# A change to a kernel

A Trainium2 kernel in raw Bass. Each change is traced through the code before it is run; then its result is given, and at the end why.

## The inputs

The reference program's inputs, by name, type and shape:

~~~text
L0_attn_a_x: float32 [16, 512, 128]
L0_attn_a_Wqk: float32 [128, 256]
L0_attn_a_bqk: float32 [256]
L0_attn_a_Wv: float32 [128, 128]
L0_attn_a_bv: float32 [128]
L0_attn_a_Wn: float32 [128, 16]
L0_attn_a_bn: float32 [16]
L0_attn_a_Wo: float32 [128, 128]
L0_attn_a_bo: float32 [128]
L0_attn_b_wq: float32 [128, 128]
L0_attn_b_bq: float32 [128]
L0_attn_b_wk: float32 [128, 128]
L0_attn_b_bk: float32 [128]
L0_attn_b_wv: float32 [128, 128]
L0_attn_b_bv: float32 [128]
L0_attn_b_wo: float32 [128, 128]
L0_attn_b_bo: float32 [128]
L0_ffn_router_w: float32 [128, 16]
L0_ffn_gate_w: float32 [16, 128, 128]
L0_ffn_up_w: float32 [16, 128, 128]
L0_ffn_down_w: float32 [16, 128, 128]
~~~

## The kernel

This version passes the check below. Parts that the changes do not touch are left out, as marked.

~~~python
from contextlib import ExitStack
import concourse.bass as bass
from concourse import mybir
F32 = mybir.dt.float32
BF16 = mybir.dt.bfloat16
I32 = mybir.dt.int32
U32 = mybir.dt.uint32
ALU = mybir.AluOpType
ACT = mybir.ActivationFunctionType
AX = mybir.AxisListType
P = 128
D = 128
H = 16
DH = D // H
GH = 4
NG = H // GH
E = 16
K = 2
B = 16
SEQ = 512
TB = SEQ // P
T = B * SEQ
NT = T // P
# ... lines 24 to 36 left out
TOPU = 6
QG = P // NG
# ... lines 39 to 44 stand in the diff
CALLS = B + 3
LNMAX = -(-K * CAP // UR)
def build(nc, w, out):
    ctx = ExitStack()
    with ctx:
        def sb(name, shape, dt=F32):
            return ctx.enter_context(nc.sbuf_tensor(name, shape, dt))
        def pb(name):
            return ctx.enter_context(nc.psum_tensor(name, [P, 512], F32))
        def sem(name):
            return ctx.enter_context(nc.semaphore(name))
# ... lines 56 to 58 left out
        sent = sb("sent", [P, NT * K])
# ... lines 60 to 70 left out
        a_wo = sb("a_wo", [P, D])
        b_wq = sb("b_wq", [P, D])
# ... lines 73 to 81 stand in the diff
        ones = sb("ones", [P, P])
        zeros = sb("zeros", [P, UT * D])
        onesb = sb("onesb", [P, P], BF16)
        before = sb("before", [P, P], BF16)
        causal = sb("causal", [P, P])
        block8 = sb("block8", [P, P])
        headpos = sb("headpos", [P, H, DH])
        headof = sb("headof", [P, H])
        inturn = sb("inturn", [P, GH])
# ... lines 91 to 110 left out
        xna = sb("xna", [P, TB, D])
        xnT = sb("xnT", [P, SEQ])
        xnf = [sb(f"xnf{h}", [P, TB, D]) for h in range(2)]
        xfT = sb("xfT", [P, SEQ])
# ... lines 115 to 161 left out
        apart = [sb(f"apart{h}", [P, GH, SEQ]) for h in range(2)]
# ... lines 163 to 166 left out
        hid = [sb(f"hid{h}", [P, GT, D]) for h in range(2)]
        hidT = [sb(f"hidT{h}", [P, GT, D]) for h in range(2)]
# ... lines 169 to 175 stand in the diff
        VSTEP = D + DH
        stm = [sb(f"stm{h}", [P, D]) for h in range(2)]
        ctxT = sb("ctxT", [P, SEQ])
        smax = [sb(f"smax{h}", [P, TB, H]) for h in range(2)]
        mT = sb("mT", [H, SEQ])
        m8 = sb("m8", [H, SLOTU])
        m8i = sb("m8i", [H, SLOTU], U32)
        m8f = sb("m8f", [H, SLOTU])
        idg = sb("idg", [H, H, SLOTU])
        idc = sb("idc", [P, 1])
        qsel = sb("qsel", [P, P])
# ... lines 187 to 189 left out
        ainv = sb("ainv", [P, 1])
        cxm = sb("cxm", [P, P])
        cwo = sb("cwo", [P, D])
        pair = [ctx.enter_context(nc.psum_tensor(f"pair{i}", [P, 2, 512], F32)) for i in range(RING)]
        bank = [pb(f"bank{i}") for i in range(2)] + [pair[i // 2][:, i % 2, :] for i in range(2 * RING)]
        names = ("w_in w_in2 vm_zero consts1 consts2 consts3 headof_done kbias_done qbias_done ms0 ms1 wnr x_in0 x_in1 bias_added " + " ".join(f"{k}_{n}" for k in ("att", "ffn") for n in "xn_ready tp_done xT_ready".split()) + " stats moments rs rstd_ready "
                 ""
                 "x1_ready logits_done lmax_done lsub_done lexp_done lsum_done linv_done top_done topi_done topf_done oneh_done "
                 "rank_done rkoh_done rk_done ohnew_done ohsum_done keep_done sbase_done soff_done sval_done sgo_done slots_ready "
                 "w_ready sent0 sent1 counts_done tb table_done tables zeroed stored_all "
# ... lines 200 to 206 stand in the diff
        block = ctx.enter_context(nc.Block())
        def tiles_of(b):
# ... lines 209 to 212 left out
        def settle(eng):
            eng.sem_inc(s["settled"], 1)
        AHEAD = 16
        def each_batch(eng, body):
            body(0, 0, 0, last=False)
            with eng.Fori(0, B // 2 - 2) as i:
# ... lines 219 to 224 stand in the diff
            eng.wait_ge(s["tables"], 2 * layer + 1)
            for e in experts:
                row = eng.value_load(tails[0:1, e:e + 1], min_val=0, max_val=DUMMY - UR)
                eng.dma_start(disp[bass.ds(row, UR), :].rearrange("(p a) d -> p (a d)", a=UT),
                              zeros[:, :]).then_inc(s["zeroed"], 16)
        @block.sync
        def _(sp):
            for h in range(2):
                sp.sem_inc(s[f"y_out{h}"], AHEAD)
            for dst, src in ((a_wq[:, :], w["a_Wqk"][:, 0:D]), (a_wk[:, :], w["a_Wqk"][:, D:2 * D]),
# ... lines 235 to 243 left out
                sp.dma_start(dst, src).then_inc(s["w_in"], 16)
# ... lines 245 to 251 left out
            for dst, src in ((gu_w[:, :, 0:D], w["f_gate"].rearrange("e d h -> d e h")),
                             (gu_w[:, :, D:2 * D], w["f_up"].rearrange("e d h -> d e h")),
                             (dn_w[:, :, :], w["f_down"].rearrange("e d h -> d e h")),
                             (b_wq[:, :], w["b_wqT"]), (b_wk[:, :], w["b_wkT"]),
# ... lines 256 to 263 stand in the diff
                for h in range(2):
                    x_ahead(i, h)
# ... lines 266 to 268 left out
            def experts(layer):
# ... lines 270 to 272 left out
                for h in range(2):
                    sp.wait_ge(s[f"sent{h}"], 16 * TB * K * (B // 2) * (layer + 1))
# ... lines 275 to 310 left out
        def _(pool):
            pool.sem_inc(s["xnf_free"], 2)
# ... lines 313 to 339 left out
            pool.affine_select(out=bv, in_=bv, compare_op=ALU.is_ge, fill=0.0, base=0,
                               pattern=[[-DH, H], [0, DH]], channel_multiplier=1).then_inc(s["ms1"], 1)
# ... lines 342 to 353 left out
            def send(g, i, h):
                pool.wait_ge(s["slots_ready"], g + 1)
                settle(pool)
                for j in range(TB):
                    for k in range(K):
                        pool.indirect_dma_start(
# ... lines 360 to 365 stand in the diff
                pool.wait_ge(s["slg_ready"], g + 1)
                settle(pool)
# ... lines 368 to 375 left out
            def add_bias(b, g, row):
# ... lines 377 to 379 left out
                pool.tensor_tensor(xb, xb, row[:, :].unsqueeze(1).to_broadcast([P, TB, D]), ALU.add).then_inc(s["bias_added"], 1)
            pool.wait_ge(s["w_in"], 16 * 13)
            def masked_v(b, h, c, first=False):
                pool.wait_ge(s["tok_ready"], 2 * b + 2)
                if not first:
                    pool.wait_ge(s["pv_done"], (b - 1) * UA + GH * (c + 1))
                settle(pool)
                dst = vm[:, c, :].rearrange("p (j x) -> p j x", x=VSTEP)[:, :, 0:D].rearrange(
                    "p j (g y) -> p j g y", y=GH * DH)[:, :, :, 0:DH]
                src = toks[h][:, c, D:2 * D].rearrange("p (g j d) -> p j g d", g=NG, j=GH)
                pool.tensor_copy(dst, src).then_inc(s["vm_ready"], 1)
            def attention_a(b, u, h, last=True, next=True, fetch=True):
                if next:
                    for c in range(TB - 1):
                        masked_v(b + 1, 1 - h, c)
# ... lines 395 to 400 stand in the diff
            for c in range(TB):
# ... lines 402 to 408 stand in the diff
            fetch(1, 1)
            fetched(0, 1)
            def selected_rows(b):
# ... lines 412 to 430 stand in the diff
                for h in range(2):
                    fetch(2 * i + h + 1 + B, 1 - h)
                    fetched(i + B // 2, h)
            fetch(2 * B - 1, 1)
# ... lines 435 to 437 left out
        def _(act):
            act.sem_inc(s["hidT_ready"], 1)
            act.wait_ge(s["w_in"], 16 * 13)
            act.activation(a_wnr[:, :].rearrange("p (h d) -> p h d", h=H),
                           a_wn[:, :].unsqueeze(2).to_broadcast([P, H, DH]), ACT.Copy).then_inc(s["wnr"], 1)
            act.activation(cols[:, 2:3], cols[:, 5:6], ACT.Copy, scale=-1.0).then_inc(s["wnr"], 1)
            act.wait_ge(s["wnr"], 2)
# ... lines 445 to 459 stand in the diff
            act.wait_ge(s["kbias_done"], 1)
            def front_a(b, h):
                turned(b, "att", xnT, bank[3])
                act.wait_ge(s["n_done"], b + 1)
                act.activation(einv[:, :], bank[3][:, :], ACT.Exp, bias=cols[:, 2:3], scale=-1.0).then_inc(s["einv_ready"], 1)
                act.wait_ge(s["k_done"], b + 1)
                for j in range(GH):
                    last = act.activation(apart[h][:, j, :], bank[3][:, :], ACT.Identity, bias=kbias[:, j:j + 1],
                                          scale=inturn[:, j:j + 1])
                last.then_inc(s["kT_ready"], 1)
            def context_a(b):
                act.wait_ge(s["pv_done"], b * UA + UA)
                act.activation(ctxT[:, :], bank[1][:, :], ACT.Copy).then_inc(s["ctxT_ready"], 1)
# ... lines 473 to 490 left out
            def experts(layer):
                base = layer * GROUPS
                def xT(g, h):
                    act.wait_ge(s["xe_tp"], g + 1 + base)
                    act.activation(xeT[h][:, :, :].rearrange("p j d -> p (j d)"), bank[0][:, :], ACT.Copy).then_inc(s["xeT_ready"], 1)
# ... lines 496 to 501 left out
                def hT(g, h):
                    act.wait_ge(s["hid_tp"], g + 1 + base)
                    act.activation(hidT[h][:, :, :].rearrange("p j d -> p (j d)"), bank[1][:, :], ACT.Copy).then_inc(s["hidT_ready"], 1)
# ... lines 505 to 519 left out
                silu(GROUPS - 1, 1)
# ... lines 521 to 536 stand in the diff
                               accum_out=asum[:, 0:1]).then_inc(s["aexp_done"], 1)
            def largest(b):
                act.wait_ge(s["mT_done"], b + 1)
                act.activation(mT[:, :], bank[0][0:H, :], ACT.Copy, scale=SCALE).then_inc(s["mTs_done"], 1)
# ... lines 541 to 572 stand in the diff
            apply_norm(B - 1, 2 * B - 1, xnf[1], "ffn", 0, B + 2 + CALLS)
            finish(B - 1)
            experts(1)
        @block.vector
        def _(dve):
            dve.sem_inc(s["y_ready"], 1)
            dve.sem_inc(s["rk_done"], 1)
            dve.wait_ge(s["consts2"], 1)
            dve.tensor_reduce(headof[:, :], headpos[:, :, :], AX.X, ALU.add).then_inc(s["headof_done"], 1)
            dve.wait_ge(s["headof_done"], 1)
            dve.tensor_reduce(inturn[:, :], headof[:, :].rearrange("p (g j) -> p j g", j=GH), AX.X,
                              ALU.add).then_inc(s["consts3"], 1)
            dve.wait_ge(s["consts3"], 1)
            dve.wait_ge(s["w_in"], 16 * 13)
            dve.tensor_scalar(kbias[:, :], inturn[:, :], cols[:, 1:2], None, ALU.mult).then_inc(s["kbias_done"], 1)
# ... lines 588 to 593 left out
            def row_moments(call, W):
                dve.wait_ge(s["stats"], call + 1)
# ... lines 596 to 599 left out
                dve.wait_ge(s["moments"], call + 1)
                dve.tensor_scalar(lnv[:, 0:W], mv[:, 0:W, 1], EPS, None, ALU.add).then_inc(s["rs"], 1)
                dve.tensor_scalar(lnh[:, 0:W], mv[:, 0:W, 1], EPS, -0.5, ALU.add, ALU.mult)
                dve.wait_ge(s["rs"], call * 11 + 1)
                dve.tensor_scalar(lny[0][:, 0:W].bitcast(I32), lnv[:, 0:W].bitcast(I32), -0.5, float(0x5f3759df),
                                  ALU.mult, ALU.add).then_inc(s["rs"], 1)
            def newton(call, W, steps):
                for r in steps:
                    y, z = lny[r % 2], (lny[1 - r % 2] if r < 2 else rstd)
                    dve.wait_ge(s["rs"], call * 11 + 2 + 3 * r)
                    dve.tensor_tensor(lnt[:, 0:W], y[:, 0:W], y[:, 0:W], ALU.mult).then_inc(s["rs"], 1)
                    dve.wait_ge(s["rs"], call * 11 + 3 + 3 * r)
                    dve.tensor_tensor(lnu[:, 0:W], lnt[:, 0:W], lnh[:, 0:W], ALU.mult).then_inc(s["rs"], 1)
                    dve.wait_ge(s["rs"], call * 11 + 4 + 3 * r)
                    dve.scalar_tensor_tensor(out=z[:, 0:W], in0=lnu[:, 0:W], scalar=1.5, in1=y[:, 0:W],
                                             op0=ALU.add, op1=ALU.mult).then_inc(s["rs"], 1)
            def row_shift(call, W):
                dve.wait_ge(s["rs"], call * 11 + 11)
                dve.scalar_tensor_tensor(out=nmr[:, 0:W], in0=mv[:, 0:W, 0], scalar=-1.0, in1=rstd[:, 0:W],
                                         op0=ALU.mult, op1=ALU.mult).then_inc(s["rstd_ready"], 1)
# ... lines 620 to 632 left out
            def route_max(g, at):
                lg = at[:, 0:TB * E].rearrange("p (t e) -> p t e", e=E)
                dve.wait_ge(s["logits_done"], g + 1)
                dve.tensor_reduce(lmax[:, :], lg, AX.X, ALU.max).then_inc(s["lmax_done"], 1)
                dve.wait_ge(s["lmax_done"], g + 1)
                dve.tensor_tensor(lsub[:, :, :], lg, lmax[:, :].unsqueeze(2).to_broadcast([P, TB, E]),
                                  ALU.subtract).then_inc(s["lsub_done"], 1)
            def route_top(g):
                dve.wait_ge(s["lexp_done"], g + 1)
                settle(dve)
                for j in range(TB):
                    last = dve.max(top8[:, j, :], lexp[:, j, :])
                last.then_inc(s["top_done"], 1)
                dve.tensor_reduce(lsum[:, :], lexp[:, :, :], AX.X, ALU.add).then_inc(s["lsum_done"], 1)
                dve.wait_ge(s["top_done"], g + 1)
                settle(dve)
                for j in range(TB):
                    last = dve.max_index(top8i[:, j, :], top8[:, j, :], lexp[:, j, :])
                last.then_inc(s["topi_done"], 1)
                dve.wait_ge(s["lsum_done"], g + 1)
                dve.reciprocal(linv[:, :], lsum[:, :]).then_inc(s["linv_done"], 1)
                dve.wait_ge(s["topi_done"], g + 1)
                dve.tensor_copy(topf[:, :, :], top8i[:, :, 0:K]).then_inc(s["topf_done"], 1)
                dve.wait_ge(s["linv_done"], g + 1)
                dve.tensor_tensor(topw[:, :, :], top8[:, :, 0:K], linv[:, :].unsqueeze(2).to_broadcast([P, TB, K]), ALU.mult)
                dve.wait_ge(s["topf_done"], g + 1)
                for k in range(K):
                    last = dve.tensor_tensor(oneh[:, :, k, :], eiota[:, :].unsqueeze(1).to_broadcast([P, TB, E]),
                                             topf[:, :, k:k + 1].to_broadcast([P, TB, E]), ALU.is_equal)
                last.then_inc(s["oneh_done"], 1)
                dve.wait_ge(s["oneh_done"], g + 1)
                dve.tensor_reduce(ohnew[:, :], oneh[:, :, :, :].rearrange("p t k e -> p (k e) t"), AX.X,
                                  ALU.add).then_inc(s["ohnew_done"], 1)
                dve.tensor_scalar(sbase[:, :, :], topf[:, :, :], float(SPAN), None, ALU.mult).then_inc(s["sbase_done"], 1)
            def route_rows(b, g, h, at):
# ... lines 668 to 673 left out
                dve.tensor_reduce(rank[:, :, :].rearrange("p t k -> p (t k)"), rkoh[:, :, :], AX.X, ALU.add).then_inc(s["rk_done"], 1)
# ... lines 675 to 828 left out
            def add_choice(b, h, k, done):
                for j in range(TB):
                    xb = xs[:, b * TB + j, :]
                    last = dve.scalar_tensor_tensor(out=xb, in0=yg[h][:, K * j + k, :],
                                                    scalar=wts[:, bass.ds((b * TB + j) * K + k, 1)], in1=xb,
                                                    op0=ALU.mult, op1=ALU.add)
# ... lines 835 to 840 left out
                add_choice(b, h, 1, s["combined"])
# ... lines 842 to 859 stand in the diff
                dve.max(m8[:, :], mT[:, :]).then_inc(s["m8_done"], 1)
                dve.wait_ge(s["m8_done"], b + 1)
                settle(dve)
                dve.max_index(m8i[:, :], m8[:, :], mT[:, :]).then_inc(s["m8i_done"], 1)
                dve.wait_ge(s["m8i_done"], b + 1)
                dve.tensor_copy(m8f[:, 0:TOPU], m8i[:, 0:TOPU]).then_inc(s["m8f_done"], 1)
                dve.wait_ge(s["m8f_done"], b + 1)
                dve.tensor_tensor(idg[:, :, :], headrow[:, :, :], m8f[:, :].unsqueeze(1).to_broadcast([H, H, SLOTU]),
                                  ALU.mult).then_inc(s["idg_done"], 1)
            def selections(b):
                dve.wait_ge(s["idx_done"], b + 1)
                dve.tensor_copy(idc[:, :], bank[1][:, P:P + 1]).then_inc(s["idc_done"], 1)
                dve.tensor_tensor(selT[:, :, :], bank[1][:, 0:P].unsqueeze(1).to_broadcast([P, TB, P]),
# ... lines 873 to 880 stand in the diff
                dve.wait_ge(s["amax_done"], b + 1)
                dve.tensor_scalar(aneg[:, :], amax[:, :], -SCALE, None, ALU.mult).then_inc(s["aneg_done"], 1)
            def context(b):
                dve.wait_ge(s["aexp_done"], b + 1)
                dve.reciprocal(ainv[:, :], asum[:, :]).then_inc(s["ainv_done"], 1)
                dve.wait_ge(s["cx_done"], b + 1)
                dve.tensor_tensor(cxm[:, :], bank[1][:, 0:P], block8[:, :], ALU.mult).then_inc(s["cx_ready"], 1)
# ... lines 888 to 938 stand in the diff
            dve.wait_ge(s["combined"], 1)
# ... lines 940 to 950 stand in the diff
            selected_q(b)
# ... lines 952 to 955 left out
            norm(B + 2 + CALLS, b)
            route_max(b + B, bank[1])
            route_top(b + B)
# ... lines 959 to 973 left out
        def _(pe):
            def turn(n, kind, src, dst=bank[0]):
                pe.wait_ge(s[kind + "_xn_ready"], n + 1)
                for j in range(TB):
                    last = pe.transpose(dst[:, j * P:(j + 1) * P], src[:, j, :], ident[:, :])
                last.then_inc(s[kind + "_tp_done"], 1)
            def logits(g, lg):
                pe.wait_ge(s["ffn_xT_ready"], g + 1)
                for j in range(TB):
                    last = pe.matmul(lg[:, j * E:(j + 1) * E], xfT[:, j * P:(j + 1) * P], rt_w[:, :], start=True, stop=True)
                last.then_inc(s["logits_done"], 1)
            def ranks(g, lg):
                pe.wait_ge(s["oneh_done"], g + 1)
                KE = K * E
                rk = lg[:, P:2 * P]
                pe.matmul(rk.rearrange("p (t n) -> p t n", n=KE), onesb[:, :],
                          ohsum[:, :].unsqueeze(1).to_broadcast([P, TB, KE]), start=True, stop=False)
                for j in range(TB - 1):
                    pe.matmul(lg[:, P + (j + 1) * KE:2 * P].rearrange("p (t n) -> p t n", n=KE), onesb[:, :],
                              oneh[:, j, :, :].rearrange("p k e -> p (k e)").unsqueeze(1).to_broadcast([P, TB - 1 - j, KE]),
                              start=False, stop=False)
                pe.matmul(rk, before[:, :], oneh[:, :, :, :].rearrange("p t k e -> p (t k e)"), start=False,
                          stop=True).then_inc(s["rank_done"], 1)
# ... lines 997 to 999 left out
            def project_nq(b, first=False):
                pe.wait_ge(s["att_xT_ready"], b + 1)
                pe.matmul(bank[3][:, :], a_wnr[:, :], xnT[:, :], start=True, stop=True).then_inc(s["n_done"], 1)
                if not first:
                    pe.wait_ge(s["rk_done"], b - 1)
                pe.matmul(bank[0][:, :], a_wq[:, :], xnT[:, :], start=True, stop=True).then_inc(s["q_done"], 1)
            def project_k(b):
                pe.wait_ge(s["einv_ready"], b + 1)
                pe.matmul(bank[3][:, :], a_wk[:, :], xnT[:, :], start=True, stop=True).then_inc(s["k_done"], 1)
# ... lines 1009 to 1018 left out
            def scores_a(b, h, m, first):
# ... lines 1020 to 1022 left out
                for j in range(GH):
                    for q in range(2):
                        at = slice(QG * (g + q), QG * (g + q + 1))
# ... lines 1026 to 1036 left out
            def values(b, h, m):
# ... lines 1038 to 1044 left out
                for j in range(GH):
                    for q in range(2):
                        at = QG * (g + q)
# ... lines 1048 to 1052 left out
            def out_a(b):
                pe.wait_ge(s["ctxT_ready"], b + 1)
                pe.wait_ge(s["rk_done"], b + 1)
# ... lines 1056 to 1099 left out
            ranks(b, bank[0])
# ... lines 1101 to 1105 left out
                    last = pe.matmul(bank[1][0:1, n * UNITS:(n + 1) * UNITS], src[:, 0:1], ident[:, 0:UNITS], start=True, stop=True)
                last.then_inc(s["table_done"], 1)
# ... lines 1108 to 1114 stand in the diff
                        last = pe.transpose(bank[0][:, j * P:(j + 1) * P], xe[r][:, j, :], ident[:, :])
                    last.then_inc(s["xe_tp"], 1)
# ... lines 1117 to 1167 left out
            def project_q(n):
                pe.wait_ge(s["att_xT_ready"], n + B + 1)
                pe.matmul(bank[0][:, :], b_wq[:, :], xnT[:, :], start=True, stop=True).then_inc(s["bproj_done"], 1)
            def project_k(n):
                pe.wait_ge(s["qm_ready"], n + 1)
                pe.matmul(bank[0][:, :], b_wk[:, :], xnT[:, :], start=True, stop=True).then_inc(s["bproj_done"], 1)
            def project_tokens(n, half):
                if half:
                    pe.wait_ge(s["btok_ready"], 2 * n + 1)
                else:
                    pe.wait_ge(s["bkT_ready"], n + 1)
                for j in range(2):
                    t = 2 * half + j
                    last = pe.matmul(bank[0][:, j * 2 * D:(j + 1) * 2 * D], xnT[:, t * P:(t + 1) * P], b_wqv[:, :],
                                     start=True, stop=True)
# ... lines 1183 to 1199 stand in the diff
            def spread_indices(b):
                pe.wait_ge(s["idg_done"], b + 1)
                idr = idg[:, :, :].rearrange("h a u -> h (a u)")
                pe.matmul(bank[1][:, 0:P], ones[0:H, :], idr, start=True, stop=True)
                pe.matmul(bank[1][:, P:P + 1], idr, ones[0:H, 0:1], start=True, stop=True).then_inc(s["idx_done"], 1)
            def select_q(b, h):
                pe.wait_ge(s["sel_done"], b + 1)
                pe.wait_ge(s["btok_ready"], 2 * b + 2)
                for t in range(TB):
                    last = pe.matmul(bank[1][:, 0:P], toks[h][:, t, 0:D], selT[:, t, :], start=(t == 0), stop=(t == TB - 1))
# ... lines 1210 to 1216 stand in the diff
                    last = pe.transpose(bank[1][:, t * P:(t + 1) * P], aexp[:, t * P:(t + 1) * P], ident[:, :])
                last.then_inc(s["aeT_done"], 1)
            def context(b, h):
                pe.wait_ge(s["aeT_ready"], b + 1)
                for t in range(TB):
                    last = pe.matmul(bank[1][:, 0:P], toks[h][:, t, D:2 * D], aexpT[:, t * P:(t + 1) * P], start=(t == 0), stop=(t == TB - 1))
                last.then_inc(s["cx_done"], 1)
            def context_out(b):
                pe.wait_ge(s["cx_ready"], b + 1)
                pe.matmul(bank[1][:, 0:D], cxm[:, :], b_wo[:, :], start=True, stop=True).then_inc(s["cw_done"], 1)
            def scatter_context(b):
                pe.wait_ge(s["selrow_done"], b + 1)
                pe.wait_ge(s["cw_ready"], b + 1)
# ... lines 1230 to 1281 stand in the diff
            turn_exp(b)
            context(b, 1)
            context_out(b)
            scatter_context(b)
            turn(b + B, "ffn", xnf[1])
            logits(b + B, bank[1])
            ranks(b + B, bank[1])
# ... lines 1289 to 1310 left out
~~~

## The check

Each version is built for the chip and then run in the instruction-level simulator with its race detector on. The run must end, and the outputs must be finite and agree with the reference within bounds. A version can fail by a data race, a semaphore race, a deadlock, NaN or inf, wrong values, a read of memory that it has not written, or a refusal by the build. The simulator fills memory that was never written with NaN and refuses most reads of bytes that still belong to an earlier tile.

## Change 1, to the kernel above

~~~diff
--- before.py
+++ after.py
@@ -39,6 +39,8 @@
 UA = TB * NG
 RING = 3
 PAIRS = TB * H // 2
+HALF = SEQ // 2
+LOWEST = -3.0e38
 SLOTU = 8
 EPS = 1e-5
 SCALE = float(DH) ** -0.5
@@ -73,9 +75,8 @@
         b_wk = sb("b_wk", [P, D])
         b_wqv = sb("b_wqv", [P, 2 * D])
         b_wo = sb("b_wo", [P, D])
-        cols = sb("cols", [P, 6])
+        cols = sb("cols", [P, 7])
         a_kvb = sb("a_kvb", [P, 2 * D])
-        b_qvb = sb("b_qvb", [P, 2 * D])
         a_bo = sb("a_bo", [P, D])
         b_bo = sb("b_bo", [P, D])
         ident = sb("ident", [P, P])
@@ -169,7 +170,10 @@
         ye = [sb(f"ye{h}", [P, GT, D]) for h in range(2)]
         einv = sb("einv", [P, SEQ])
         qTs = [sb(f"qT{h}", [P, SEQ]) for h in range(2)]
-        kTs = [sb(f"kT{h}", [P, SEQ]) for h in range(2)]
+        kTs = [sb(f"kT{h}", [P, SEQ + HALF]) for h in range(2)]
+        rel = [sb(f"rel{n}", [P, 2, HALF]) for n in range(RING)]
+        voutb = sb("voutb", [P, D])
+        vbias = sb("vbias", [P, P])
         pT = [sb(f"pT{n}", [P, GH, P]) for n in range(4)]
         selT, sel, aexp, aexpT = pT[0], *(t[:, :, :].rearrange("p a b -> p (a b)") for t in pT[1:])
         toks = [sb(f"tok{h}", [P, TB, 2 * D]) for h in range(2)]
@@ -200,7 +204,7 @@
                  "xe_in0 xe_in1 xe_tp xeT_ready gu_done silu_done hid_done hid_tp hidT_ready y_done y_ready xe_in2 xe_in3 y_out0 y_out1 "
                  "slg_ready got0 got1 comb0 combined "
                  "n_done q_done k_done kv_done einv_ready qT_ready kT_ready tok_ready vm_ready pv_done sc_done pT_ready state_done stm_ready ctxT_ready o_done "
-                 "bproj_done tokproj_done btok_ready qm_ready bkT_ready selrow_done bsc_done bmax_done mT_done mTs_done m8_done m8i_done m8f_done idg_done "
+                 "bproj_done tokproj_done btok_ready qm_ready bkT_ready selrow_done bsc_done relu_done bmax_done kdiff_done vbias_done vout_done voutb_done mT_done mTs_done m8_done m8i_done m8f_done idg_done "
                  "idx_done idc_done sel_done qsel_done qsel_ready att_done amax_done aneg_done aexp_done aeT_done aeT_ready cx_done cx_ready "
                  "cw_done ainv_done cw_ready bo_done x_out settled xnf_free fetched")
         s = {n: sem(n) for n in names.split()}
@@ -219,6 +223,14 @@
                 body(2 * i + 1, i, 1)
                 body(2 * i + 2, i + 1, 0)
             body(B - 3, B // 2 - 2, 1)
+            body(B - 2, B // 2 - 1, 0, fetch=False)
+            body(B - 1, B // 2 - 1, 1, next=False, fetch=False)
+        def each_batch_b(eng, body):
+            body(0, 0, 0, last=False, before=False)
+            body(1, 0, 1, before=False)
+            with eng.Fori(0, B // 2 - 2) as i:
+                body(2 * i + 2, i + 1, 0)
+                body(2 * i + 3, i + 1, 1)
             body(B - 2, B // 2 - 1, 0, fetch=False)
             body(B - 1, B // 2 - 1, 1, next=False, fetch=False)
         def clear_tails(eng, layer, experts):
@@ -256,8 +268,7 @@
                              (b_wqv[:, 0:D], w["b_wqT"]), (b_wqv[:, D:2 * D], w["b_wvT"]), (b_wo[:, :], w["b_woT"]),
                              (cols[:, 3:4], w["b_bq"].rearrange("(p a) -> p a", a=1)),
                              (cols[:, 4:5], w["b_bk"].rearrange("(p a) -> p a", a=1)),
-                             (b_qvb[:, 0:D], w["b_bq"].rearrange("(a n) -> a n", a=1).to_broadcast([P, D])),
-                             (b_qvb[:, D:2 * D], w["b_bv"].rearrange("(a n) -> a n", a=1).to_broadcast([P, D])),
+                             (cols[:, 6:7], w["b_bv"].rearrange("(p a) -> p a", a=1)),
                              (b_bo[:, :], w["b_bo"].rearrange("(a n) -> a n", a=1).to_broadcast([P, D]))):
                 sp.dma_start(dst, src).then_inc(s["w_in2"], 16)
             with sp.Fori(1, B // 2 - 1) as i:
@@ -360,6 +371,7 @@
                             out=disp, out_offset=bass.IndirectOffsetOnAxis(ap=sli[h][:, K * j + k:K * j + k + 1], axis=0),
                             in_=xnf[h][:, j, :], in_offset=None, bounds_check=DUMMY - 1, oob_is_err=False,
                         ).then_inc(s[f"sent{h}"], 16)
+            def sent(i, h):
                 pool.wait_ge(s[f"sent{h}"], (i + 1) * 16 * TB * K)
                 pool.sem_inc(s["xnf_free"], 1)
             def fetch(g, h):
@@ -395,6 +407,7 @@
                 add_bias(b, b, a_bo)
                 if last:
                     send(b - 1, u + h - 1, 1 - h)
+                    sent(u + h - 1, 1 - h)
                 if next:
                     masked_v(b + 1, 1 - h, TB - 1)
             pool.wait_ge(s["vm_zero"], 1)
@@ -402,7 +415,8 @@
                 masked_v(0, 0, c, True)
             each_batch(pool, attention_a)
             send(B - 1, B // 2 - 1, 1)
-            pool.wait_ge(s["w_in2"], 16 * 13)
+            sent(B // 2 - 1, 1)
+            pool.wait_ge(s["w_in2"], 16 * 12)
             pool.wait_ge(s["stored_all"], 1)
             fetch(0, 0)
             fetched(0, 0)
@@ -412,19 +426,31 @@
                 pool.wait_ge(s["idc_done"], b + 1)
                 settle(pool)
                 pool.tensor_scalar(sel[:, :], tokrow[:, :], idc[:, 0:1], None, ALU.is_equal).then_inc(s["selrow_done"], 1)
-            def body(b, u, h, last=True, next=True, fetch_=True):
+            def key_differences(n, k):
+                pool.wait_ge(s["bkT_ready"], n + 1)
+                settle(pool)
+                pool.tensor_tensor(kTs[k][:, SEQ:], kTs[k][:, 0:HALF], kTs[k][:, HALF:SEQ], ALU.subtract).then_inc(s["kdiff_done"], 1)
+            def body(b, u, h, last=True, next=True, fetch_=True, before=True):
                 if fetch_:
                     fetch(b + 2, h)
+                if before:
+                    send(b - 2 + B, u - 1 + B // 2, h)
                 if last:
                     selected_rows(b - 1)
                 if fetch_:
                     fetched(u + 1, h)
                 add_bias(b, b + B, b_bo)
-                if last:
-                    send(b - 1 + B, u + h - 1 + B // 2, 1 - h)
-            each_batch(pool, lambda b, u, h, last=True, next=True, fetch=True: body(b, u, h, last, next, fetch))
+                if next:
+                    key_differences(b + 1, 1 - h)
+                if before:
+                    sent(u - 1 + B // 2, h)
+            key_differences(0, 0)
+            each_batch_b(pool, lambda b, u, h, last=True, next=True, fetch=True, before=True: body(b, u, h, last, next, fetch, before))
+            send(2 * B - 2, B - 1, 0)
+            sent(B - 1, 0)
             selected_rows(B - 1)
             send(2 * B - 1, B - 1, 1)
+            sent(B - 1, 1)
             pool.wait_ge(s["stored_all"], 2)
             fetch(B, 0)
             with pool.Fori(0, B // 2 - 1) as i:
@@ -445,15 +471,17 @@
             def turned(n, kind, dst, src=bank[0]):
                 act.wait_ge(s[kind + "_tp_done"], n + 1)
                 act.activation(dst[:, :], src[:, :], ACT.Copy).then_inc(s[kind + "_xT_ready"], 1)
-            def apply_norm(b, n, dst, kind, q, call):
-                act.wait_ge(s["rstd_ready"], call + 1)
-                if kind == "ffn":
-                    act.wait_ge(s["xnf_free"], n + 1)
-                for j in range(TB):
+            def apply_norm(b, n, dst, kind, q, call, tiles=range(TB)):
+                if 0 in tiles:
+                    act.wait_ge(s["rstd_ready"], call + 1)
+                    if kind == "ffn":
+                        act.wait_ge(s["xnf_free"], n + 1)
+                for j in tiles:
                     at = q * TB + j
                     last = act.activation(dst[:, j, :], xs[:, b * TB + j, :], ACT.Identity, bias=nmr[:, at:at + 1],
                                           scale=rstd[:, at:at + 1])
-                last.then_inc(s[kind + "_xn_ready"], 1)
+                if TB - 1 in tiles:
+                    last.then_inc(s[kind + "_xn_ready"], 1)
             def route_exp(g):
                 act.wait_ge(s["lsub_done"], g + 1)
                 act.activation(lexp[:, :, :], lsub[:, :, :], ACT.Exp).then_inc(s["lexp_done"], 1)
@@ -521,16 +549,18 @@
                 hT(GROUPS - 2, 0)
                 hT(GROUPS - 1, 1)
             experts(0)
-            act.wait_ge(s["w_in2"], 16 * 13)
-            def masked_q(n, k):
-                act.wait_ge(s["bproj_done"], 2 * n + 1)
-                for j in range(GH):
+            act.wait_ge(s["w_in2"], 16 * 12)
+            def masked_q(n, k, turns=range(GH)):
+                if 0 in turns:
+                    act.wait_ge(s["bproj_done"], 2 * n + 1)
+                for j in turns:
                     last = act.activation(apart[k][:, j, :], bank[0][:, :], ACT.Identity, bias=qbias[:, j:j + 1],
                                           scale=inturn[:, j:j + 1])
-                last.then_inc(s["qm_ready"], 1)
+                if GH - 1 in turns:
+                    last.then_inc(s["qm_ready"], 1)
             def keys(n, k):
                 act.wait_ge(s["bproj_done"], 2 * n + 2)
-                act.activation(kTs[k][:, :], bank[0][:, :], ACT.Identity, bias=cols[:, 4:5]).then_inc(s["bkT_ready"], 1)
+                act.activation(kTs[k][:, 0:SEQ], bank[0][:, :], ACT.Identity, bias=cols[:, 4:5]).then_inc(s["bkT_ready"], 1)
             def selected_exp(b):
                 act.wait_ge(s["aneg_done"], b + 1)
                 act.activation(aexp[:, :], bank[1][:, :], ACT.Exp, bias=aneg[:, 0:1], scale=SCALE,
@@ -541,32 +571,55 @@
             def turned_exp(b):
                 act.wait_ge(s["aeT_done"], b + 1)
                 act.activation(aexpT[:, :], bank[1][:, :], ACT.Copy).then_inc(s["aeT_ready"], 1)
+            def queries_values(n, k, half):
+                act.wait_ge(s["tokproj_done"], 2 * n + half + 1)
+                act.activation(toks[k][:, 2 * half:2 * half + 2, :].rearrange("p t n -> p (t n)"), bank[0][:, :],
+                               ACT.Copy).then_inc(s["btok_ready"], 1)
+            def first_half_above(b, n):
+                act.wait_ge(s["bsc_done"], b * PAIRS + n + 1)
+                act.activation(rel[n % RING][:, :, :], pair[n % RING][:, :, HALF:SEQ], ACT.Relu).then_inc(s["relu_done"], 1)
+            def body(b, u, h, last=True, next=True, fetch=True, before=True):
+                for n in range(PAIRS):
+                    first_half_above(b, n)
+                    if before and n == 0:
+                        turned(b - 2 + B, "ffn", xfT)
+                    if before and n == 2:
+                        route_exp(b - 2 + B)
+                    if last and n == 3:
+                        largest(b - 1)
+                    if next and n == 6:
+                        turned(b + 1 + B, "att", xnT)
+                    if next and n in (9, 10):
+                        masked_q(b + 1, 1 - h, range(2 * (n - 9), 2 * (n - 8)))
+                    if next and n == 15:
+                        keys(b + 1, 1 - h)
+                    if last and n == 15:
+                        selected_exp(b - 1)
+                    if last and n == 17:
+                        turned_exp(b - 1)
+                    if next and n == 20:
+                        queries_values(b + 1, 1 - h, 0)
+                    if next and n == 23:
+                        queries_values(b + 1, 1 - h, 1)
+                    if last and n in (29, 30):
+                        apply_norm(b - 1, b - 1 + B, xnf[1 - h], "ffn", 0, b + 2 + CALLS, range(2 * (n - 29), 2 * (n - 28)))
+                    if fetch and n in (30, 31):
+                        apply_norm(b + 2, b + 2 + B, xna, "att", int(last), b + 2 + CALLS, range(2 * (n - 30), 2 * (n - 29)))
             def finish(b):
                 turned(b + B, "ffn", xfT)
                 route_exp(b + B)
-            def body(b, u, h, last=True, next=True, fetch=True):
-                if last:
-                    largest(b - 1)
-                if next:
-                    turned(b + 1 + B, "att", xnT)
-                    masked_q(b + 1, 1 - h)
-                    keys(b + 1, 1 - h)
-                if last:
-                    selected_exp(b - 1)
-                    turned_exp(b - 1)
-                if last:
-                    apply_norm(b - 1, b - 1 + B, xnf[1 - h], "ffn", 0, b + 2 + CALLS)
-                if fetch:
-                    apply_norm(b + 2, b + 2 + B, xna, "att", int(last), b + 2 + CALLS)
-                if last:
-                    finish(b - 1)
             apply_norm(0, B, xna, "att", 0, CALLS)
             act.wait_ge(s["qbias_done"], 1)
+            act.wait_ge(s["vout_done"], 1)
+            act.activation(voutb[:, :], bank[1][:, 0:D], ACT.Copy).then_inc(s["voutb_done"], 1)
             turned(B, "att", xnT)
             masked_q(0, 0)
             keys(0, 0)
+            for half in range(2):
+                queries_values(0, 0, half)
             apply_norm(1, B + 1, xna, "att", 0, CALLS + 1)
-            each_batch(act, body)
+            each_batch_b(act, body)
+            finish(B - 2)
             largest(B - 1)
             selected_exp(B - 1)
             turned_exp(B - 1)
@@ -842,18 +895,19 @@
             tables(0)
             experts(0)
             dve.wait_ge(s["w_ready"], B)
-            dve.wait_ge(s["w_in2"], 16 * 13)
+            dve.wait_ge(s["w_in2"], 16 * 12)
             dve.tensor_scalar(qbias[:, :], inturn[:, :], cols[:, 3:4], None, ALU.mult).then_inc(s["qbias_done"], 1)
+            dve.tensor_scalar(vbias[:, :], block8[:, :], cols[:, 6:7], None, ALU.mult).then_inc(s["vbias_done"], 1)
             indices(0, 0)
-            def q_and_v(b, h, half):
-                dve.wait_ge(s["tokproj_done"], 2 * b + half + 1)
-                dve.tensor_tensor(toks[h][:, 2 * half:2 * half + 2, :], bank[0][:, :].rearrange("p (t n) -> p t n", t=2),
-                                  b_qvb[:, :].unsqueeze(1).to_broadcast([P, 2, 2 * D]), ALU.add).then_inc(s["btok_ready"], 1)
             def largest(b, h, n):
-                dve.wait_ge(s["bsc_done"], b * PAIRS + n + 1)
+                dve.wait_ge(s["relu_done"], b * PAIRS + n + 1)
+                settle(dve)
                 t, j, a = n // (H // 2), n % (H // 2) // 2, n % 2
-                two = smax[h][:, t, :].rearrange("p (a q j) -> p a q j", a=2, q=2)[:, a, :, j]
-                dve.tensor_reduce(two, pair[n % RING][:, :, :], AX.X, ALU.max).then_inc(s["bmax_done"], 1)
+                for q in range(2):
+                    head = (2 * a + q) * GH + j
+                    dve.tensor_tensor_reduce(out=rel[n % RING][:, q, :], in0=pair[n % RING][:, q, 0:HALF], in1=rel[n % RING][:, q, :],
+                                             scale=1.0, scalar=LOWEST, op0=ALU.add, op1=ALU.max,
+                                             accum_out=smax[h][:, t, head:head + 1]).then_inc(s["bmax_done"], 1)
             def top_queries(b):
                 dve.wait_ge(s["mTs_done"], b + 1)
                 settle(dve)
@@ -873,8 +927,10 @@
                                   tokcol[:, :].unsqueeze(2).to_broadcast([P, TB, P]), ALU.is_equal).then_inc(s["sel_done"], 1)
             def selected_q(b):
                 dve.wait_ge(s["qsel_done"], b + 1)
-                dve.tensor_tensor(qsel[:, :].rearrange("p (h u) -> p h u", h=H), bank[1][:, 0:P].rearrange("p (h u) -> p h u", h=H),
-                                  headof[:, :].unsqueeze(2).to_broadcast([P, H, SLOTU]), ALU.mult).then_inc(s["qsel_ready"], 1)
+                dve.scalar_tensor_tensor(out=qsel[:, :].rearrange("p (h u) -> p h u", h=H),
+                                         in0=bank[1][:, 0:P].rearrange("p (h u) -> p h u", h=H), scalar=cols[:, 3:4],
+                                         in1=headof[:, :].unsqueeze(2).to_broadcast([P, H, SLOTU]), op0=ALU.add,
+                                         op1=ALU.mult).then_inc(s["qsel_ready"], 1)
             def selected_max(b):
                 dve.wait_ge(s["att_done"], b + 1)
                 dve.tensor_reduce(amax[:, :], bank[1][:, :], AX.X, ALU.max).then_inc(s["amax_done"], 1)
@@ -888,51 +944,48 @@
             def context_out(b):
                 dve.wait_ge(s["cw_done"], b + 1)
                 dve.wait_ge(s["ainv_done"], b + 1)
-                dve.tensor_scalar(cwo[:, :], bank[1][:, 0:D], ainv[:, 0:1], None, ALU.mult).then_inc(s["cw_ready"], 1)
+                dve.scalar_tensor_tensor(out=cwo[:, :], in0=bank[1][:, 0:D], scalar=ainv[:, 0:1], in1=voutb[:, :],
+                                         op0=ALU.mult, op1=ALU.add).then_inc(s["cw_ready"], 1)
             def residual(b):
                 dve.wait_ge(s["bias_added"], b + B + 1)
                 dve.wait_ge(s["bo_done"], b + 1)
                 xb = xs[:, tiles_of(b), :]
                 dve.tensor_tensor(xb, xb, bank[1][:, :].rearrange("p (t d) -> p t d", t=TB), ALU.add).then_inc(s["x1_ready"], 1)
                 dve.wait_ge(s["x1_ready"], b + B + 1)
-            def body(b, u, h, last=True, next=True, fetch=True):
+            def body(b, u, h, last=True, next=True, fetch=True, before=True):
                 for n in range(PAIRS):
                     largest(b, h, n)
                     if fetch and n == 0:
                         indices(b + 2, h)
-                    if last and n == 2:
+                    if before and n == 1:
+                        route_max(b - 2 + B, bank[1])
+                    if before and n == 3:
+                        route_top(b - 2 + B)
+                    if last and n == 4:
                         top_queries(b - 1)
-                    if last and n == 4:
+                    if before and n == 6:
+                        route_rows(b - 2, b - 2 + B, h, bank[1])
+                    if last and n == 8:
                         selections(b - 1)
-                    if last and n == 7:
+                    if last and n == 10:
                         selected_q(b - 1)
-                    if last and n == 10:
+                    if last and n == 13:
                         selected_max(b - 1)
-                    if last and n == 14:
+                    if last and n == 18:
                         context(b - 1)
-                    if next and n == 15:
-                        q_and_v(b + 1, 1 - h, 0)
-                    if last and n == 17:
+                    if last and n == 21:
                         context_out(b - 1)
-                    if fetch and n == 18:
+                    if fetch and n == 22:
                         add_first(b + 2, h, b + 2)
-                    if next and n == 18:
-                        q_and_v(b + 1, 1 - h, 1)
-                    if fetch and n == 19:
+                    if fetch and n == 23:
                         add_second(b + 2, h, b + 2)
-                    if last and n == 20:
+                    if last and n == 24:
                         residual(b - 1)
-                    if fetch and n == 20:
+                    if fetch and n == 24:
                         dve.wait_ge(s["combined"], b + 3)
-                    if 20 <= n < 24:
+                    if 24 <= n < 28:
                         norm(b + 2 + CALLS, *([b - 1] if last else []), *([b + 2] if fetch else []),
-                             parts=((0,), (1,), (2,), (3, 4))[n - 20])
-                    if last and n == 27:
-                        route_max(b - 1 + B, bank[1])
-                    if last and n == 28:
-                        route_top(b - 1 + B)
-                    if last and n == 31:
-                        route_rows(b - 1, b - 1 + B, 1 - h, bank[1])
+                             parts=((0,), (1,), (2,), (3, 4))[n - 24])
             indices(1, 1)
             add_first(0, 0, 0)
             add_second(0, 0, 0)
@@ -940,11 +993,14 @@
             norm(CALLS, 0)
             add_first(1, 1, 1)
             add_second(1, 1, 1)
-            for half in range(2):
-                q_and_v(0, 0, half)
+            dve.wait_ge(s["voutb_done"], 1)
             dve.wait_ge(s["combined"], 2)
             norm(CALLS + 1, 1)
-            each_batch(dve, body)
+            each_batch_b(dve, body)
+            b = B - 2
+            route_max(b + B, bank[1])
+            route_top(b + B)
+            route_rows(b, b + B, 0, bank[1])
             b = B - 1
             top_queries(b)
             selections(b)
@@ -1108,7 +1164,7 @@
             def experts(layer):
                 base = layer * GROUPS
                 pe.wait_ge(s["tables"], 2 * (layer + 1))
-                pe.wait_ge(s["w_in2"], 16 * 13)
+                pe.wait_ge(s["w_in2"], 16 * 12)
                 def turn_x(g, r, i):
                     pe.wait_ge(s[f"xe_in{r}"], (i + 1 + layer * (GROUPS // NX)) * 16 * GU)
                     for j in range(GT):
@@ -1183,17 +1239,17 @@
                 last.then_inc(s["tokproj_done"], 1)
             def scores(b, h, n, first):
                 t, j, a = n // (H // 2), n % (H // 2) // 2, n % 2
-                if n >= RING:
-                    pe.wait_ge(s["bmax_done"], b * PAIRS + n - RING + 1)
-                elif not first:
-                    pe.wait_ge(s["bmax_done"], b * PAIRS - (PAIRS - 1 - n) % RING)
                 for q in range(2):
+                    if n >= RING:
+                        pe.wait_ge(s["bmax_done"], 2 * (b * PAIRS + n - RING) + q + 1)
+                    elif not first:
+                        pe.wait_ge(s["bmax_done"], 2 * (b * PAIRS - (PAIRS - 1 - n) % RING) + q - 1)
                     at = slice(QG * (2 * a + q), QG * (2 * a + q + 1))
-                    last = pe.matmul(pair[n % RING][:, q, :], apart[h][at, j, t * P:(t + 1) * P], kTs[h][at, :],
+                    last = pe.matmul(pair[n % RING][:, q, :], apart[h][at, j, t * P:(t + 1) * P], kTs[h][at, HALF:],
                                      start=True, stop=True)
                 last.then_inc(s["bsc_done"], 1)
             def turn_largest(b, h):
-                pe.wait_ge(s["bmax_done"], b * PAIRS + PAIRS)
+                pe.wait_ge(s["bmax_done"], 2 * (b * PAIRS + PAIRS))
                 for t in range(TB):
                     last = pe.transpose(bank[0][0:H, t * P:(t + 1) * P], smax[h][:, t, :], ident[:, :])
                 last.then_inc(s["mT_done"], 1)
@@ -1210,7 +1266,7 @@
                 last.then_inc(s["qsel_done"], 1)
             def selected_scores(b, h):
                 pe.wait_ge(s["qsel_ready"], b + 1)
-                pe.matmul(bank[1][:, :], qsel[:, :], kTs[h][:, :], start=True, stop=True).then_inc(s["att_done"], 1)
+                pe.matmul(bank[1][:, :], qsel[:, :], kTs[h][:, 0:SEQ], start=True, stop=True).then_inc(s["att_done"], 1)
             def turn_exp(b):
                 pe.wait_ge(s["aexp_done"], b + 1)
                 for t in range(TB):
@@ -1230,52 +1286,62 @@
                 for t in range(TB):
                     last = pe.matmul(bank[1][:, t * D:(t + 1) * D], sel[:, t * P:(t + 1) * P], cwo[:, :], start=True, stop=True)
                 last.then_inc(s["bo_done"], 1)
-            def body(b, u, h, last=True, next=True, fetch=True):
+            def body(b, u, h, last=True, next=True, fetch=True, before=True):
                 pe.wait_ge(s["bkT_ready"], b + 1)
+                pe.wait_ge(s["kdiff_done"], b + 1)
                 for n in range(PAIRS):
                     scores(b, h, n, not last)
-                    if last and n == 1:
+                    if before and n == 0:
+                        turn(b - 2 + B, "ffn", xnf[h])
+                    if before and n == 1:
+                        logits(b - 2 + B, bank[1])
+                    if last and n == 3:
                         turn_largest(b - 1, 1 - h)
-                    if last and n == 4:
-                        spread_indices(b - 1)
-                    if next and n == 5:
+                    if before and n == 6:
+                        ranks(b - 2 + B, bank[1])
+                    if next and n == 6:
                         if last:
                             pe.wait_ge(s["mTs_done"], b)
                         turn(b + 1 + B, "att", xna)
-                    if last and n == 7:
+                    if last and n == 8:
+                        if before:
+                            pe.wait_ge(s["rk_done"], b + B)
+                        spread_indices(b - 1)
+                    if next and n == 9:
+                        project_q(b + 1)
+                    if last and n == 10:
                         select_q(b - 1, 1 - h)
-                    if next and n == 8:
-                        project_q(b + 1)
-                    if last and n == 9:
+                    if last and n == 13:
                         selected_scores(b - 1, 1 - h)
-                    if next and n == 10:
+                    if next and n == 14:
                         project_k(b + 1)
-                    if last and n == 13:
+                    if last and n == 16:
                         turn_exp(b - 1)
-                    if last and n == 14:
+                    if last and n == 18:
                         context(b - 1, 1 - h)
-                    if next and n == 15:
+                    if next and n == 19:
                         project_tokens(b + 1, 0)
-                    if last and n == 17:
+                    if last and n == 21:
                         context_out(b - 1)
-                    if next and n == 18:
+                    if next and n == 22:
                         project_tokens(b + 1, 1)
-                    if last and n == 20:
+                    if last and n == 24:
                         scatter_context(b - 1)
-                    if last and n == 26:
-                        turn(b - 1 + B, "ffn", xnf[1 - h])
-                    if last and n == 27:
-                        logits(b - 1 + B, bank[1])
-                    if last and n == 31:
-                        ranks(b - 1 + B, bank[1])
+            pe.wait_ge(s["vbias_done"], 1)
+            pe.matmul(bank[1][:, 0:D], vbias[:, :], b_wo[:, :], start=True, stop=True).then_inc(s["vout_done"], 1)
             turn(B, "att", xna)
             project_q(0)
             project_k(0)
             for half in range(2):
                 project_tokens(0, half)
-            each_batch(pe, body)
+            each_batch_b(pe, body)
+            b = B - 2
+            turn(b + B, "ffn", xnf[0])
+            logits(b + B, bank[1])
+            ranks(b + B, bank[1])
             b = B - 1
             turn_largest(b, 1)
+            pe.wait_ge(s["rk_done"], 2 * B)
             spread_indices(b)
             select_q(b, 1)
             selected_scores(b, 1)
~~~

### Trace

1. Inventory.
- Constants: HALF=256 and LOWEST. UA, RING=3 and PAIRS=32 are unchanged.
- Buffers: `cols` widens to 7 and `b_qvb` goes. `kTs` is 768 wide. `rel` (3×[P,2,256]), `voutb` and `vbias` are new.
- Semaphores `relu_done kdiff_done vbias_done vout_done voutb_done` are new.
- `each_batch_b` is new, with a `before` flag. The w_in2 loads and waits go from 13 to 12.
- Pool: `sent` is split from `send`, `key_differences` is added and `send` moves to b-2.
- ACT: norm and masked queries are split, Relu per pair is added, and token copies move here from DVE.
- DVE: `largest` is two fused ops, `q_and_v` goes, and biases move into `selected_q` and `context_out`. Routing moves one body later.
- PE: per-q waits, shifted positions, and one `vout` matmul into bank[1].

2. Loads. The list holds gate, up, down, b_wq, b_wk (5), b_wqv twice and b_wo (8), cols 3, 4, 6 (11), b_bo (12). The printed w_in2 waits on Pool, ACT, DVE and PE all say 16*12. Column 6 is first read by `vbias`, after DVE's wait.

3. Arithmetic of the maximum. Scores use `kTs[h][at, HALF:]`, columns 256..767: the high keys, then low minus high. PSUM columns 0:256 hold q·hi and 256:512 hold q·(lo-hi). Relu of the second plus the first is max(lo,hi), and op1 max reduces it. The smax column `(2*a+q)*GH+j` matches the old `(a q j)` view. One PSUM input and one SBUF input is legal on VectorE. Does adding in place on `rel` hurt? Output and in1 coincide exactly, and with a PSUM input there is no 2-port mode.

4. `bmax_done`, now two per pair. At n=3, b=0, q=0 the wait is 1 and q=1 waits 2: pair 0's two reads. For b=1, n=0: (31)%3=1, giving 2*(32-1)-1=61. Pair[0] was last used by n=30, whose q=0 read is increment 61. n=1: 2*32-1=63, n=31's first. n=2: (29)%3=2, giving 59, n=29's first. With q=1 each rises by one. `turn_largest` waits 64 per batch. All agree.

5. `rel[n%3]` reuse. ACT writes it after `bsc_done` n+1; that matmul followed PE's wait for both DVE reads of n-3. Matmuls complete in program order, as the Trainium skill's TensorE page says, so the increment on the q=1 matmul covers q=0. DVE waits `relu_done`, so ACT has left both banks before DVE enters. PE's early q=0 rewrite touches another bank than DVE's q=1 read.

6. `kTs`. Pool writes 512:768 after `bkT_ready` n+1, which follows `project_k(n)` in PE body n-1 at pair 14, after all scores of n-2. `selected_scores(n-2)` sits at pair 13 of the same body, before it, so ACT's rewrite of 0:512 is also late enough. PE waits `kdiff_done` b+1; Pool issues key 0 before the loop and b+1 in body b. That supplies every batch.

7. Bank[0] in body b. Pair 0 turns xnf; its `ffn_xn_ready` comes from ACT at pair 30 of body b-1, behind the token copy at 23 on ACT's FIFO. `turn_largest` at 3 follows `logits`, which waited `ffn_xT_ready`. For b=1 there is no such turn, but bmax 64 needs relu 31, after the copy. The att turn at 6 waits `mTs_done` b. At b=0 it waits `att_xn_ready` B+2, which ACT issues after both copies. Then project_q (xT ready), project_k (`qm_ready`), tokens (`bkT_ready`, `btok_ready` 2n+1). Each has a reader's signal before it.

8. Bank[1]. Logits of b-2 at pair 1 follow residual(b-2) through norm, apply_norm and the turn. Ranks wait `oneh_done`, after DVE's logits reads. `spread_indices` at 8 waits `rk_done` b+B; with the initial 1, g=b-2+B gives g+2=b+B. Final: g=2B-2 gives 2B, as printed. For b=1 bank[1] last held vout; DVE waited `voutb_done` before the loop, and spread waits DVE's `idg_done`. The inner part of `route_rows` is left out.

9. Could the new interleave deadlock? PE at n needs DVE n-3, DVE at n needs ACT n. ACT 0 needs PE 0; DVE 1 needs logits PE 1; ACT 2 needs DVE 1; DVE 3 needs ACT 2; ACT 3 needs PE 3. PE 6 needs DVE 3; DVE 4 needs ACT 3; DVE 6 needs PE 6; PE 8 needs DVE 6 and 4; DVE 8 needs PE 8; PE 10 needs DVE 8. PE 13 needs DVE 10, DVE 13 needs PE 13, PE 14 needs ACT 10, ACT 15 needs PE 14 and DVE 13. PE 16, ACT 17, PE 18, DVE 18, PE 21, DVE 21, PE 24 follow in turn; tokens go PE 19, ACT 20, PE 22, ACT 23. Norm ends at DVE 27, ACT 29 uses it. No backward edge appears.

10. Pool in body b: send(b-2) needs DVE 6, `selected_rows` DVE 8, `key_differences(b+1)` ACT 15, all in the same body. PE 24 needs `selrow_done`, DVE 22 needs `fetched`, both already earlier in Pool's order. `add_bias` waits are left out. `xnf_free`: apply_norm(b-1) waits b+B, i.e. 2+B+(b-2), met by `sent(b-3)` in Pool body b-1. Last: 2B=32=2+16+14, sends 0..13. `sent` index u-1+B//2 equals batch b-2's place on its half; the tail uses B-1 for both halves.

11. Removed `q_and_v` waits. At start they kept norm(CALLS+1) from overwriting `rstd`/`nmr` under apply_norm(0). `dve.wait_ge(s["voutb_done"], 1)` replaces them, since ACT issues that copy after apply_norm(0). In the loop, DVE's `relu_done` waits do it. ACT's token writes into `toks[1-h]` follow PE `context(b-1)` at 18, because project_tokens is at 19.

12. Bias algebra. Query bias is added before the head mask in `selected_q`. Softmax weights sum to one after `ainv`, so adding `(block8*bv)^T @ wo` per slot is exact. Slots 6 and 7 may carry bias only, finite; whether their rows scatter rests on unchanged index setup, largely omitted. `voutb` is written once and DVE waits for it before the loop.

13. Tail. `finish(B-2)` precedes `largest(B-1)` on ACT; PE and DVE use the same order: turn, logits, ranks, then turn_largest. xnf[0] is batch 14's. `each_batch_b` yields 0,1, 2..13, 14, 15 with u=b//2.

14. Space: growth is 6144+2048+1024+4-1024 = 8196 bytes per partition; the total cannot be formed.

15. Weighing. No printed line yields a fault. The riskiest new access is ACT's write of `rel` and PE's per-bank overwrite of a pair, closed by `2 * (b * PAIRS + n - RING) + q + 1`. What remains is space, the fused op's acceptance and omitted lines. The forecast is a pass.

Verdict before the run: it passes the check (chance of passing: 79 in 100).

### Result

The version passed the check. It also gave the right result on a Trainium2 chip.

## Why change 1 passed

A near version failed with a data race:

~~~text
RaceCondition: Single-core race (core 0)
WRITE(spill) without proper synchronization with prior op WRITE(spill) which is DVE instruction #1567, but this WRITE is only synchronized with DVE instructions through #1566.
Prior Instruction I-5423 : DVE TENSOR_TENSOR_REDUCE_ADD_MAX wait:S[relu_done]>=1 out=[dt.float32@spill_set:[[256, 128], [1, 256]], dt.float32@smax0_set:[[64, 128], [1, 1]]] in=[dt.float32@pair0_set:[[1024, 128], [1, 256]], dt.float32@rel0_set:[[512, 128], [1, 256]], -300000000000000000000000000000000000000, 1] isa_opcode=174 verify=True op_name=TENSOR_TENSOR_REDUCE_ADD_MAX rd1_en=True subdim=0 shape=CustomDveShape.TTSS imm2=0.0 row=1 perf_max=0 stateful=False 
[cut]
~~~

From that version to this one (the hunks that bear on the fault; 3 others are left out):

~~~diff
--- before.py
+++ after.py
@@ -173,5 +173,4 @@
         kTs = [sb(f"kT{h}", [P, SEQ + HALF]) for h in range(2)]
         rel = [sb(f"rel{n}", [P, 2, HALF]) for n in range(RING)]
-        spill = sb("spill", [P, HALF])
         voutb = sb("voutb", [P, D])
         vbias = sb("vbias", [P, P])
@@ -903,8 +902,9 @@
             def largest(b, h, n):
                 dve.wait_ge(s["relu_done"], b * PAIRS + n + 1)
+                settle(dve)
                 t, j, a = n // (H // 2), n % (H // 2) // 2, n % 2
                 for q in range(2):
                     head = (2 * a + q) * GH + j
-                    dve.tensor_tensor_reduce(out=spill[:, :], in0=pair[n % RING][:, q, 0:HALF], in1=rel[n % RING][:, q, :],
+                    dve.tensor_tensor_reduce(out=rel[n % RING][:, q, :], in0=pair[n % RING][:, q, 0:HALF], in1=rel[n % RING][:, q, :],
                                              scale=1.0, scalar=LOWEST, op0=ALU.add, op1=ALU.max,
                                              accum_out=smax[h][:, t, head:head + 1]).then_inc(s["bmax_done"], 1)
~~~

The easiest place to break was the full-size output of the fused maximum, which nothing reads. In the near version both `tensor_tensor_reduce` calls of a pair, and all later ones, wrote `spill`. The message's prior instruction, I-5423 (DVE #1567, `relu_done`>=1, `pair0`, `rel0`, `smax0`), wrote `spill`; the later write was synchronized only through #1566. Its partner is cut off; it is likely the q=1 call, for which `largest` prints no wait on the first call.

The rule comes from the message: two VectorE instructions that write the same bytes need a synchronizing wait or an explicit drain between them, even though they are on one engine. Here `out=rel[n % RING][:, q, :]` gives q=0 and q=1 disjoint halves, and the next pairs other buffers. Slot reuse at n+3 is ordered: PE waits for both `bmax_done` increments of pair n, its matmul raises `bsc_done`, ACT rewrites `rel` and raises `relu_done`, on which DVE waits. Output and `in1` are the same bytes of one instruction.

The diff also adds `settle(dve)`; its effect alone was not run. The near version was not run on the chip. The Trainium skill's PSUM page calls VectorE's queue strict FIFO, and `spill` is never read, so harm there looks unlikely. This version did run correctly on the chip.

The trace in hindsight. The forecast was right. Steps 4 and 5 decided it: the recounted waits 61, 63 and 59 and the `bsc_done` chain order every reuse of a pair and of `rel`. Step 3 cleared the in-place output. None stated that two neighbouring fused outputs must not share bytes without a wait or an explicit drain between them, which is what the near version broke. Step 10 left `add_bias` waits open, step 8 the inside of `route_rows`, step 12 the index setup for slots 6 and 7, and step 14 the space total. The pass settles that the build accepts the space and the fused op, and that no fault in those omitted lines surfaced under the check.

To carry over. When a fused reduce is added whose elementwise output nobody reads, check that output as a write: successive calls into one scratch buffer need a wait or an explicit drain between them, or disjoint bytes with each reuse ordered, as by the semaphore chain here.
